# A change to a kernel

A Trainium2 kernel in raw Bass. Each change is traced through the code before it is run; then its result is given, and at the end why.

## The inputs

From the reference program:

~~~python
kernel_name = 'mk_gnn_preln_d4_gnn_r8_034a32'
~~~

The reference program's inputs, by name, type and shape:

~~~text
x: float32 [6250, 128]
src: int32 [100000]
dst: int32 [100000]
edge_attr_64: float32 [100000, 64]
edge_weight: float32 [100000]
edge_weight1: float32 [100000, 1]
L0_gnn_Wf1: float32 [1, 64]
L0_gnn_bf1: float32 [64]
L0_gnn_Wf2: float32 [64, 64]
L0_gnn_bf2: float32 [64]
L0_gnn_Wi1: float32 [128, 128]
L0_gnn_bi1: float32 [128]
L0_gnn_Wi2: float32 [128, 128]
L0_gnn_bi2: float32 [128]
L0_gnn_gamma: float32 [128]
L0_gnn_beta: float32 [128]
L0_gnn_mov_mean: float32 [128]
L0_gnn_mov_var: float32 [128]
L1_gnn_W: float32 [2, 128, 128]
L1_gnn_att_src: float32 [2, 128]
L1_gnn_att_dst: float32 [2, 128]
L1_gnn_bias: float32 [2, 128]
L1_gnn_gamma: float32 [2, 128]
L1_gnn_beta: float32 [2, 128]
L2_gnn_global_state: float32 [64]
L2_gnn_Wm1: float32 [128, 256]
L2_gnn_bm1: float32 [128]
L2_gnn_Wm2: float32 [128, 128]
L2_gnn_bm2: float32 [128]
L2_gnn_Wu1: float32 [128, 320]
L2_gnn_bu1: float32 [128]
L2_gnn_Wu2: float32 [128, 128]
L2_gnn_bu2: float32 [128]
L2_gnn_ln_g: float32 [128]
L2_gnn_ln_b: float32 [128]
L3_gnn_W: float32 [128, 128]
L3_gnn_att_src: float32 [8, 16]
L3_gnn_att_dst: float32 [8, 16]
L3_gnn_bias: float32 [128]
~~~

## The kernel

This version passes the check below. Parts that the changes do not touch are left out, as marked.

~~~python
from contextlib import ExitStack, contextmanager
import concourse.bass as bass
from concourse import mybir
F32 = mybir.dt.float32
I32 = mybir.dt.int32
BF16 = mybir.dt.bfloat16
ALU = mybir.AluOpType
ACT = mybir.ActivationFunctionType
AX = mybir.AxisListType
P = 128
N = 6250
E = 100000
D = 128
EA = 64
NF = 64
NODE_TILES = -(-N // P)
# ... lines 17 to 20 left out
FULL = N // P
REST = N - FULL * P
EP, EC = 128, 784
WHOLE = E // EP
SPILL = E - EP * WHOLE
G = 8
MAX_TILES = (E + NODE_TILES * (P - 1)) // P
NT = -(-MAX_TILES // (2 * G)) * 2 * G
ITERS = NT // (2 * G)
SLOTS = NT * P
# ... lines 31 to 36 stand in the diff
CH = EC // CHUNKS
CR = CH // (2 * SC)
RW = 72
R_DLOC, R_SRC, R_POS, R_W, R_SLOC = 64, 65, 66, 67, 68
AW = D + 8
# ... lines 42 to 48 left out
class Steps:
    def __init__(self, eng, sem, start=0):
        self.eng, self.sem, self.start, self.n = eng, sem, start, 0
    def then(self, ins):
        ins.then_inc(self.sem, 1)
        self.n += 1
        self.eng.wait_ge(self.sem, self.start + self.n)
def later(i):
    return not (isinstance(i, int) and i == 0)
def looped(eng, n, body):
    body(0, True)
    with eng.Fori(1, n) as i:
        body(i, False)
def gnn(nc, a, out):
    ctx = ExitStack()
    names = [0]
    def sem(name):
        names[0] += 1
        return nc.alloc_semaphore(name=f"{name}_{names[0]}")
    @contextmanager
    def stage_of_work():
        before = nc.snapshot_sems()
# ... lines 71 to 73 left out
    def dram(name, shape, dt=F32):
        return nc.dram_tensor(name, shape, dt, kind="Internal").ap()
    def sbuf(stack, name, shape, dt=F32):
        names[0] += 1
        return stack.enter_context(nc.sbuf_tensor(f"{name}_{names[0]}", shape, dt))
    rec_d = dram("edge_records", [SLOTS, RW])
# ... lines 80 to 85 stand in the diff
            return sbuf(ctx, name, shape, dt)
        bank = [ctx.enter_context(nc.psum_tensor(f"bank{i}", [P, 512], F32)) for i in range(8)]
        iota_row = sb("iota_row", [P, P])
# ... lines 89 to 91 left out
        src_ix = sb("src_ix", [P, NT + DEEP * G], I32)
        tile_of_d = sb("tile_of_d", [1, NTP], I32)
        acc_of_d = sb("acc_of_d", [1, NTP], I32)
        acc_of_s = sb("acc_of_s", [1, NTP], I32)
# ... lines 96 to 101 left out
        rows = [edge_buf[:, h * G * AW:(h + 1) * G * AW].rearrange("p (j w) -> p j w", j=G) for h in range(2)]
# ... lines 103 to 155 left out
        def setup():
# ... lines 157 to 175 left out
            row = [carve(acc_arena, [EP, EC], I32) for q in range(2)]
# ... lines 177 to 213 left out
            with stage_of_work():
                attr_in, meta_in, scattered = ([sem(f"{n}{h}") for h in range(2)] for n in ("attr_in", "meta_in", "scattered"))
                tick, cleared, root_asked, root_done, chunk_ready, chunk_steps, x_in, msgs_padded = (
                    sem(n) for n in ("tick", "cleared", "root_asked", "root_done", "chunk_ready", "chunk_steps", "x_in",
                                     "msgs_padded"))
                attr_v = a["edge_attr_64"][0:EP * WHOLE].rearrange("(p c) w -> p c w", c=WHOLE)
                spill_set = sem("spill_set")
# ... lines 221 to 224 left out
                nodes_in = sem("nodes_in")
                consts, pads, edges_in, weights_in, filled, steps_v, steps_p = (
                    sem("consts"), sem("pads"), sem("edges_in"), sem("weights_in"), sem("filled"),
                    sem("steps_v"), sem("steps_p"))
                loop_a, loop_b, loop_c, counts_ready, offs_in_psum = (
                    sem(n) for n in ("loop_a", "loop_b", "loop_c", "counts_ready", "offs_in_psum"))
                src_keys, sign_sums = sem("src_keys"), sem("sign_sums")
                filt_ready, cos_ready, upto_ready, upto_turned, reached_ready, tiles_counted = (
                    sem(n) for n in ("filt_ready", "cos_ready", "upto_ready", "upto_turned", "reached_ready", "tiles_counted"))
                tanh_ready, tanh_used = ([sem(f"{n}{h}") for h in range(2)] for n in ("tanh_ready", "tanh_used"))
                masked_s, slots_s, heads_in, att_ready, filter_taken = (
                    sem(n) for n in ("masked_s", "slots_s", "heads_in", "att_ready", "filter_taken"))
                wT_ready, wT_copied, cvec_ready, steps_a = sem("wT_ready"), sem("wT_copied"), sem("cvec_ready"), sem("steps_a")
                x_zero, bnv, bns = sem("x_zero"), sem("bnv"), sem("bns")
                NW = len(vec) + len(mat) + 7 + 9 + len(bias_row)
                with nc.Block() as block:
                    @block.sync
                    def _(sp):
# ... lines 243 to 271 left out
                        sp.dma_start(X[0:REST, FULL, :], a["x"][FULL * P:N, :]).then_inc(x_in, 16)
                        sp.wait_ge(pads, 1)
                        sp.dma_start(rec_d.rearrange("(k p j) w -> p k (j w)", p=P, j=G),
                                     pad_rec[:, :].unsqueeze(1).to_broadcast([P, NT // G, G * RW])).then_inc(filled, 16)
# ... lines 276 to 282 left out
                        def body(i, first):
                            if not isinstance(i, int):
                                pad_messages(i * part - part, part)
                            for h in range(2):
# ... lines 287 to 293 left out
                                else:
                                    sp.dma_start(rec[h][:, :, 0:EA],
                                                 attr_v[:, bass.ds((2 * i + h) * SC, SC), :]).then_inc(attr_in[h], 16)
# ... lines 297 to 341 left out
                        def body(i, first):
                            for h in range(2):
                                pool.wait_ge(loop_b, i * 12 + 8)
                                nc.gpsimd.tensor_tensor(cums[h][:, 1, :], cums[h][:, 1, :], eqs[h][:, 1, :], ALU.mult).then_inc(masked_s, 1)
                                pool.wait_ge(masked_s, i * 2 + h + 1)
                                if not (first and h == 0):
                                    pool.wait_ge(slots_s, i * 2 + h)
                                nc.gpsimd.tensor_tensor(pos[1][:, 0:CH], pos[1][:, 0:CH], cums[h][:, 1, :], ALU.add) \
                                    .then_inc(slots_s, 1)
# ... lines 351 to 372 left out
                        def body(i, first, last=False):
                            for h in range(2):
                                pe.wait_ge(tanh_ready[h], i * 2 + 2)
                                for q in range(2):
                                    ins = nc.tensor.matmul(bank[6 + q][0:EP, 0:EC // 2], diag[h][0:EP, 0:EP],
                                                           th[h][:, q * (EC // 2):(q + 1) * (EC // 2)],
                                                           start=first and h == 0, stop=last and h == 1)
                                ins.then_inc(tanh_used[h], 1)
# ... lines 381 to 416 left out
                    def _(act):
                        st = Steps(act, steps_a)
                        act.wait_ge(src_keys, 1)
                        def sign_round(i, first):
                            for h in range(2):
# ... lines 422 to 424 left out
                                nc.scalar.activation(equal[2 * h + 1], key[1], ACT.Sign, scale=-1.0,
                                                     bias=sign_at[:, bass.ds(b, 1)],
                                                     accum_out=signs[:, bass.ds(b + 1, 1)]).then_inc(sign_sums, 1)
                        looped(act, NB2 // 2, sign_round)
                        act.wait_ge(filt_ready, 1)
                        def body(i, first):
                            for h in range(2):
                                if not first:
                                    act.wait_ge(tanh_used[h], i)
                                f = i * 2 + h
                                nc.scalar.activation(diag[h], ident[:, :], ACT.Copy, scale=wf2_sum[:, bass.ds(f, 1)]) \
                                    .then_inc(tanh_ready[h], 1)
                                nc.scalar.activation(th[h], wt, ACT.Tanh, bias=fbias[0:EP, bass.ds(f, 1)],
                                                     scale=fscale[0:EP, bass.ds(f, 1)]).then_inc(tanh_ready[h], 1)
# ... lines 439 to 452 left out
                        def rounds(lo, hi):
                            def body(i, first):
                                for h in range(2):
                                    if first:
                                        act.wait_ge(cleared, 2)
                                    else:
                                        act.wait_ge(scattered[h], i * (16 * SC))
                                    nc.scalar.copy(rec[h][:, :, EA:EA + 5], meta[:, bass.ds((2 * i + h) * SC, SC), :]) \
                                        .then_inc(meta_in[h], 1)
                                    nc.scalar.copy(ixs[h], row[0][:, bass.ds((2 * i + h) * SC, SC)]).then_inc(meta_in[h], 1)
# ... lines 463 to 481 left out
                    def _(dve):
# ... lines 483 to 501 left out
                        def count_round(i, first):
                            for h in range(2):
# ... lines 504 to 506 left out
                                v.tensor_scalar(equal[2 * h], key[0], iota_row[0:EP, bass.ds(b, 1)], 0.0,
                                                ALU.is_equal, ALU.add, accum_out=count[0][:, bass.ds(b, 1)]).then_inc(loop_a, 1)
# ... lines 509 to 647 left out
        class Dense:
            def __init__(self, work, roots=0, on_pool=None):
                steps, pool_steps, pool_done, asked, done = (
                    sem(n) for n in ("dense_steps", "pool_steps", "pool_done", "asked", "done"))
# ... lines 652 to 685 left out
        def node_product(srcs, ws, after, before=None, normed=None, cols=D, w2=None, bias=None, store=None,
                         behind=None):
            k = len(srcs)
            norm_done, ready, turned, turned_sb, in_hid, hid_ready, prod, taken, steps, stored = (
                sem(n) for n in ("norm_done", "ready", "turned", "turned_sb", "in_hid", "hid_ready", "prod", "taken", "steps", "stored"))
            turns = 2 if k == 1 else 1
            dve_copies = normed is not None and before is None
            with nc.Block() as block:
# ... lines 694 to 717 left out
                if store:
                    @block.sync
                    def _(sp):
                        table, rows_out, words = store
# ... lines 722 to 733 left out
                def _(pe):
# ... lines 735 to 746 left out
                    def first(g):
# ... lines 748 to 804 left out
        def softplus_product(src, w1, bias, w2, before, after):
            flat = [t[:, :, :].rearrange("p b f -> p (b f)") for t in (XI, Y)]
            words = GN * P
            ready, turned, turned_sb, in_hid, z_out, absolute, exps, logs, halves, prod, taken, steps = (
                sem(n) for n in ("ready", "turned", "turned_sb", "in_hid", "z_out", "absolute", "exps", "logs", "halves",
                                 "prod", "taken", "steps"))
            half_groups = (0, NG // 2, NG)
            half = [slice(half_groups[n] * words, half_groups[n + 1] * words) for n in range(2)]
            with nc.Block() as block:
# ... lines 814 to 864 left out
                def _(act):
# ... lines 866 to 879 left out
                    for n in range(2):
                        nc.scalar.activation(flat[1][:, half[n]], flat[1][:, half[n]], ACT.Exp, bias=zero1[:, :], scale=-1.0) \
                            .then_inc(exps, 1)
                    for n in range(2):
                        act.wait_ge(exps, n + 1)
                        nc.scalar.activation(flat[1][:, half[n]], flat[1][:, half[n]], ACT.Ln, bias=one1[:, :]).then_inc(logs, 1)
        one1 = sb("one1", [P, 1])
        HALVES = ROUNDS * DEEP
        Yflat = Y[:, :, :].rearrange("p b f -> p (b f)")
# ... lines 889 to 894 stand in the diff
        adc = sb("adc", [P, NBP * 48], BF16)
        turned_buf = sb("turned_buf", [P, DEEP * G * P // 2])
        words = G * P // 2
# ... lines 898 to 904 stand in the diff
        def onehot(h, loc):
            return nc.vector.tensor_tensor(tiles_of_half(oh[h]), bank[4][:, 0:P].unsqueeze(1).to_broadcast([P, G, P]),
                                           loc.to_broadcast([P, G, P]), ALU.is_equal)
        sums = [ACC[:, :, :].rearrange("p b w -> p (b w)"), Hflat]
        def node_tiles(engine, tiles, n, halves=1):
            return nc.values_load_multi_w_load_instructions(
                tiles[0:1, bass.ds(n * G, halves * G)], engines=[engine], min_val=0,
                max_val=(NODE_TILES - 1) * (AW if tiles is not tile_of_d else 1),
                skip_runtime_bounds_check_because="setup cuts them at NODE_TILES - 1")[1]
        def known(n, least):
            return not isinstance(n, int) or n >= least
        class Places:
            def __init__(self, sets, per_bank):
                self.sets, self.per_bank, self.banks = sets, per_bank, -(-G // per_bank)
# ... lines 919 to 922 left out
        def sum_tiles(pe, n, q, places, onehots, messages, w, added):
            if known(n, places.sets):
# ... lines 925 to 931 left out
        def add_to(dve, n, q, places, accs, at, w, summed, signals, added):
            dve.wait_ge(summed, signals)
# ... lines 934 to 940 left out
        def layer0_dst_pass():
            rec_in, scaled, sent, kept, oh_out, turned_out = (
                [sem(f"{n}{h}") for h in range(2)] for n in ("rec_in", "scaled", "sent", "kept", "oh_out", "turned_out"))
            oh_ready, pe_done, ohT_ready, narrowed, psum_free = (
                sem(n) for n in ("oh_ready", "pe_done", "ohT_ready", "narrowed", "psum_free"))
            cleared = sem("cleared")
            fields = XI[:, :, :].rearrange("p b f -> p (b f)")[:, 0:NT * 5].rearrange("p (t k) -> p t k", k=5)
            rec_v = rec_d.rearrange("(k p j) w -> k p (j w)", p=P, j=G)
            with nc.Block() as block:
                @block.sync
                def _(sp):
                    def keep_onehots(i, h):
                        sp.wait_ge(oh_ready, 2 * i + h + 1)
                        sp.sem_inc(spt, 1)
# ... lines 955 to 957 left out
                        sp.sem_inc(spt, 1)
                        sp.dma_start(turned_d[bass.ds(2 * i + h, 1)].rearrange("k p w -> (k p) w"), ohbT[h]) \
                            .then_inc(turned_out[h], 16)
                    def body(i, first):
                        for h in range(2):
                            if not first:
                                sp.wait_ge(kept[h], i)
                                sp.sem_inc(spt, 1)
                            sp.dma_start(recs[h][:, :, :].rearrange("p j w -> p (j w)"),
                                         rec_v[bass.ds(2 * i + h, 1)].rearrange("k p w -> (k p) w")).then_inc(rec_in[h], 16)
                            if h:
                                keep_onehots(i, 0)
                            elif not first:
                                keep_onehots(i - 1, 1)
# ... lines 972 to 977 left out
                def _(dve):
                    def prepare(i, h):
                        t = i * 2 * G + h * G
                        dve.wait_ge(rec_in[h], i * 16 + 16)
                        nc.vector.tensor_copy(fields[:, bass.ds(t, G), :], recs[h][:, :, EA:EA + 5]).then_inc(kept[h], 1)
                        dve.wait_ge(kept[h], i + 1)
                        if later(i):
                            dve.wait_ge(pe_done, i * 2 + h - 1)
                            dve.wait_ge(oh_out[h], i * 16)
                        onehot(h, fields[:, bass.ds(t, G), 0:1]).then_inc(oh_ready, 1)
                    def finish(i, h):
# ... lines 989 to 996 left out
                        dve.wait_ge(pe_done, i * 2 + h + 2)
# ... lines 998 to 1004 left out
                    for h in range(2):
                        nc.vector.memset(rows[h][:, :, D:D + 8], 0.0).then_inc(cleared, 1)
# ... lines 1007 to 1011 left out
                    def body(i, last):
                        for h in range(2):
                            nh, step = ahead(h)
                            if not (last and h == 1):
                                prepare(i + step, nh)
                            finish(i, h)
# ... lines 1018 to 1026 left out
                def _(pe):
# ... lines 1028 to 1035 left out
                    def pick(i, h):
# ... lines 1037 to 1045 left out
                        ins.then_inc(pe_done, 1)
                    turn(0, 0).then_inc(pe_done, 1)
                    def body(i, last):
                        for h in range(2):
                            nh, step = ahead(h)
                            if not (last and h == 1):
                                turn(i + step, nh)
                            pick(i, h)
# ... lines 1054 to 1058 left out
                def _(act):
                    nc.scalar.copy(ACC[:, :, :], zero1[:, :].unsqueeze(2).to_broadcast([P, NBP, AW]))
                    def copy_turned(i, h):
                        if later(i):
                            act.wait_ge(turned_out[h], i * 16)
                        act.wait_ge(pe_done, i * 2 + h + 1)
                        for n in range(2):
                            at = slice(n * 512, n * 512 + 512)
                            nc.scalar.copy(ohT[h][:, at], bank[n][:, :]).then_inc(ohT_ready, 1)
                            nc.scalar.copy(ohbT[h][:, at], bank[n][:, :]).then_inc(narrowed, 1)
                    looped(act, ITERS, lambda i, first: [copy_turned(i, h) for h in range(2)])
                @block.gpsimd
                def _(pool):
                    with pool.Fori(0, ITERS) as i:
                        for h in range(2):
                            pool.wait_ge(scaled[h], i * 4 + 4)
                            pool.sem_inc(poolt, 1)
                            for j in range(G):
                                pool.indirect_dma_start(
                                    msg_d, bass.IndirectOffsetOnAxis(ap=ixr[h][:, j:j + 1], axis=0),
                                    rows[h][:, j, 0:MW], None, bounds_check=SLOTS - 1, oob_is_err=False).then_inc(sent[h], 16)
                    for h in range(2):
                        pool.wait_ge(sent[h], 16 * G * ITERS)
        gmax, gmax_all = sb("gmax", [P, 8]), sb("gmax_all", [P, 8])
        def layer0_src_pass():
# ... lines 1084 to 1090 stand in the diff
            sent_msgs = [t[:, q * G * MW:(q + 1) * G * MW] for t in places for q in range(t.shape[1] // (G * MW))][0:deep]
            by_tile = [m.rearrange("p (j w) -> p j w", w=MW) for m in sent_msgs]
            onehots = [oh[q % oh_deep] for q in range(deep)]
            rounds = HALVES // deep
            by_vector = deep - 1
            with nc.Block() as block:
                @block.sync
                def _(sp):
                    def body(i, first):
                        for q in range(deep):
                            n = i * deep + q
                            if not first:
                                sp.wait_ge(summed, n - deep + 1)
# ... lines 1104 to 1110 stand in the diff
                        for q in range(by_vector):
                            n = i * deep + q
                            if known(n, oh_deep):
                                pool.wait_ge(summed, n - oh_deep + 1)
                                pool.sem_inc(poolt, 1)
                            pool.wait_ge(msg_in[q], i * 16 + 16)
                            pool.sem_inc(poolt, 1)
                            nc.gpsimd.tensor_tensor(tiles_of_half(onehots[q]), iota_row[:, :].unsqueeze(1).to_broadcast([P, G, P]),
                                                    by_tile[q][:, :, D:D + 1].to_broadcast([P, G, P]), ALU.subtract) \
                                .then_inc(apart[q], 1)
                    looped(pool, rounds, body)
                    nc.gpsimd.memset(gmax[:, :], 0.0).then_inc(gmax_set, 1)
                    pool.wait_ge(gmax_set, 1)
                    pool.partition_all_reduce(gmax_all[:, :], gmax[:, :], P, bass.bass_isa.ReduceOp.max).then_inc(gmax_set, 1)
                    pool.wait_ge(gmax_set, 2)
                @block.scalar
                def _(act):
                    def body(i, first):
                        for q in range(by_vector):
                            act.wait_ge(apart[q], i + 1)
                            nc.scalar.activation(onehots[q], onehots[q], ACT.Abs, bias=zero1[:, :]).then_inc(distance[q], 1)
                            act.wait_ge(distance[q], i + 1)
                            nc.scalar.activation(onehots[q], onehots[q], ACT.Relu, bias=one1[:, :], scale=-1.0) \
                                .then_inc(oh_ready[q], 1)
                    looped(act, rounds, body)
                @block.vector
                def _(dve):
# ... lines 1138 to 1141 left out
                    def onehot_here(i, q):
                        dve.wait_ge(msg_in[q], i * 16 + 16)
                        dve.wait_ge(summed, i * deep + q - oh_deep + 1)
# ... lines 1145 to 1147 left out
                    def body(i, first):
                        for pair in range(deep // 2):
                            n = i * deep + 2 * pair
                            at = node_tiles(mybir.EngineType.DVE, acc_of_s, n, 2)
                            for k in range(2):
                                add_to(dve, n + k, 2 * pair + k, two_sets, sums, at[k * G:k * G + G], D, summed, n + k + 1, added)
                            if 2 * pair + 1 == by_vector - oh_deep:
                                onehot_here(i, by_vector)
                    looped(dve, rounds, body)
                @block.tensor
                def _(pe):
                    def body(i, first):
                        for q in range(deep):
                            n = i * deep + q
                            pe.wait_ge(oh_ready[q], i + 1)
                            sum_tiles(pe, n, q, two_sets, onehots[q], by_tile[q], D, added).then_inc(summed, 1)
# ... lines 1164 to 1176 stand in the diff
        def by_head(t, heads):
            return t[:, 0:NBP * heads].rearrange("p (b k) -> p b k", k=heads)
        def each_half(eng, body):
            for q in range(DEEP):
                body(0, q, q)
            with eng.Fori(1, ROUNDS - 1) as r:
                for q in range(DEEP):
# ... lines 1184 to 1189 stand in the diff
            w, c = D + heads, D // heads
            ad, ps_self, as3 = by_head(a_dst, heads), by_head(den, heads), H[:, :, D:D + heads]
# ... lines 1192 to 1195 left out
            maxed, reduced, asked, exped, parts_ready = (
                sem(n) for n in ("maxed", "reduced", "asked", "exped", "parts_ready"))
# ... lines 1198 to 1218 left out
                return bank[q % 2][:, 384:384 + G * heads].rearrange("p (j k) -> p j k", k=heads)
            rows_in, ix_ready, oh_in, turned_in = ([sem(f"{n}{q}") for q in range(DEEP)] for n in
# ... lines 1221 to 1226 stand in the diff
                    def load(r, q, n):
                        if isinstance(n, int) and n == 2:
                            sp.wait_ge(parts_ready, 1)
                        if known(n, DEEP):
                            sp.wait_ge(pe_done, n - DEEP + 1)
                            sp.sem_inc(spt, 1)
                        sp.dma_start(ohbT[q], turned_d[bass.ds(n, 1)].rearrange("k p w -> (k p) w")).then_inc(turned_in[q], 16)
                        if known(n, DEEP):
# ... lines 1235 to 1256 stand in the diff
                            dve.wait_ge(probs, (n - 1) * exps)
                        zz = z[q % 2][:, :, 0:heads]
# ... lines 1259 to 1262 left out
                        st.then(nc.vector.tensor_tensor(zz, ring[q][:, :, D:w], ps[:, :, 0:heads], ALU.add))
# ... lines 1264 to 1266 left out
                        if known(n, 1):
                            add_sums(dve, n - 1, q - 1, two_sets, sums[0:1], acc_of_d, w, pe_done, n + 1, added)
                        if heads > 1:
                            dve.wait_ge(probs, (n + 1) * exps)
                            split = "p j (k c) -> p j k c"
                            nc.vector.tensor_tensor(ring[q][:, :, 0:D].rearrange(split, c=c),
# ... lines 1273 to 1279 stand in the diff
                    for q in range(DEEP):
                        copy_index(0, q, ix_ready)
# ... lines 1282 to 1285 left out
                    def half(r, q, n):
                        act.wait_ge(logits, n + 1)
                        if heads > 1:
                            nc.scalar.activation(weights(q), z[q % 2][:, :, 0:heads], ACT.Exp, bias=zero1[:, :]) \
                                .then_inc(probs, 1)
                        nc.scalar.activation(ring[q][:, :, D:w], z[q % 2][:, :, 0:heads], ACT.Exp, bias=zero1[:, :]) \
                            .then_inc(probs, 1)
                        if heads == 1:
                            act.wait_ge(probs, n + 1)
                            for j in range(G):
                                ins = nc.scalar.activation(ring[q][:, j, 0:D], ring[q][:, j, 0:D], ACT.Copy,
                                                           scale=ring[q][:, j, D:D + 1])
                            ins.then_inc(msg_ready, 1)
                        copy_index(r + 1, q, ix_ready)
                    each_half(act, half)
                @block.tensor
                def _(pe):
                    def pick(r, q, n):
                        at = node_tiles(mybir.EngineType.PE, tile_of_d, n)
                        pe.wait_ge(turned_in[q], r * 16 + 16)
                        for j in range(G):
                            ins = nc.tensor.matmul(picks(q)[:, j * 6 * heads:(j + 1) * 6 * heads],
                                                   ohbT[q][:, j * P:j * P + P], adc[:, bass.ds(at[j] * (6 * heads), 6 * heads)],
# ... lines 1309 to 1312 left out
                    pick(0, 1, 1).then_inc(pe_done, 1)
                    def half(r, q, n):
                        pe.wait_ge(*((msg_ready, n + 1) if heads > 1 else (logits, n + 1)))
                        if exists(n + 2):
                            pick(r + (q + 2) // DEEP, (q + 2) % DEEP, n + 2)
                        pe.wait_ge(oh_in[q], r * 16 + 16)
                        pe.wait_ge(msg_ready, n + 1)
                        sum_tiles(pe, n, q, two_sets, oh[q], ring[q], w, added).then_inc(pe_done, 1)
                    each_half(pe, half)
        def mlp_pass(table, meanwhile):
            w = D + 1
# ... lines 1324 to 1338 stand in the diff
                        h = q % 2
                        if known(n, 2):
                            sp.wait_ge(edge_done, n - 2 if known(n, 4) else 1)
                            sp.sem_inc(spt, 1)
                        sp.dma_start(recs[h][:, :, :].rearrange("p j w -> p (j w)"),
                                     rec_v[bass.ds(n, 1)].rearrange("k p w -> (k p) w")).then_inc(rec_in[h], 16)
                        if known(n, DEEP):
# ... lines 1346 to 1356 stand in the diff
                            nc.vector.tensor_tensor(hv, hv, bank[2 + k][:, :].rearrange("p (j f) -> p j f", f=D),
                                                    ALU.add).then_inc(added_rows, 1)
                        if known(n, 1):
                            add_sums(dve, n - 1, q - 1, one_set, sums[0:1], acc_of_d, w, summed, n, added)
                    for q in range(DEEP):
# ... lines 1362 to 1368 stand in the diff
                    def copy_attr(n, q):
                        if known(n, 1):
                            act.wait_ge(edge_done, n)
# ... lines 1372 to 1375 left out
                    for q in range(DEEP):
                        copy_index(0, q, ix_ready)
                    copy_attr(0, 0)
                    copy_attr(1, 1)
                    def half(r, q, n):
                        act.wait_ge(added_rows, n * 2 + 2)
                        nc.scalar.activation(ring[q][:, :, 0:D], ring[q][:, :, 0:D], ACT.Relu, bias=zero1[:, :]) \
                            .then_inc(hid_ready, 1)
                        copy_index(r + 1, q, ix_ready)
                        if exists(n + 2):
                            copy_attr(n + 2, q)
                    each_half(act, half)
                @block.tensor
                def _(pe):
                    for q in range(DEEP):
                        pe.wait_ge(ones_in[q], 1)
                    def turn_attr(r, q, n):
# ... lines 1393 to 1396 left out
                        pe.sem_inc(pe_tick, 1)
# ... lines 1398 to 1413 left out
                    def half(r, q, n):
                        if exists(n + 2):
                            turn_attr(r + (q + 2) // DEEP, (q + 2) % DEEP, n + 2)
                        if exists(n + 1):
                            edge_part(q + 1, n + 1).then_inc(edge_done, 1)
                        pe.wait_ge(oh_in[q], r * 16 + 16)
                        pe.wait_ge(hid_ready, n + 1)
                        sum_tiles(pe, n, q, one_set, oh[q], ring[q], w, added).then_inc(summed, 1)
                    each_half(pe, half)
        def gat_product(l, heads, table, normed, before=None):
# ... lines 1424 to 1461 left out
        def norm_into_x(t, gamma):
            norm_done, steps, asked, done = (sem(n) for n in ("norm_done", "steps", "asked", "done"))
# ... lines 1464 to 1560 left out
        with stage_of_work():
# ... lines 1562 to 1566 left out
            written, steps = sem("written"), sem("steps")
            parts = [slice(n * GN * 3, (n + 1) * GN * 3) for n in range(3)] + [slice(GN * 9, NBP)]
            part_ready = [sem(f"part_ready{n}") for n in range(4)]
# ... lines 1570 to 1573 left out
            with nc.Block() as block:
# ... lines 1575 to 1581 left out
                def _(sp):
                    for n, tiles in enumerate(parts):
                        whole = min(tiles.stop, FULL)
                        sp.wait_ge(part_ready[n], 1)
                        sp.dma_start(out[tiles.start * P:whole * P, :].rearrange("(b p) f -> p b f", p=P),
                                     X[:, tiles.start:whole, :]).then_inc(written, 16)
                    sp.dma_start(out[FULL * P:N, :], X[0:REST, FULL, :]).then_inc(written, 16)
                    sp.wait_ge(written, 16 * (len(parts) + 1))
def kernel(**inputs):
# ... lines 1591 to 1595 left out
    arrays, args = {}, {}
    for name, value in inputs.items():
# ... lines 1598 to 1601 left out
        args[name] = nc.dram_tensor(f"in_{name}_dram", v.shape, _mybir.dt.from_np(v.dtype), kind="ExternalInput").ap()
# ... lines 1603 to 1606 left out
~~~

## The check

Each version is built for the chip and then run in the instruction-level simulator with its race detector on. The run must end, and the outputs must be finite and agree with the reference within bounds. A version can fail by a data race, a semaphore race, a deadlock, NaN or inf, wrong values, a read of memory that it has not written, or a refusal by the build. The simulator fills memory that was never written with NaN and refuses most reads of bytes that still belong to an earlier tile.

## Change 1, to the kernel above

~~~diff
--- before.py
+++ after.py
@@ -31,6 +31,8 @@
 NTP = NT + G
 DEEP = 4
 ROUNDS = ITERS * 2 // DEEP
+SPANS = ROUNDS // 2
+SPAN = 2 * DEEP
 SC = 14
 CHUNKS = 7
 NO_NODE = 63 * P
@@ -80,6 +82,8 @@
     msg_d = dram("layer0_messages", [SLOTS, MW])
     oh_d = dram("onehots", [NT // G, P, G * P])
     turned_d = dram("onehots_turned", [NT // G, P, G * P], BF16)
+    named_d = dram("rows_named", [SPANS, P], I32)
+    staged_d = dram("rows_staged", [SPANS, P, D + 8])
     tab_d = [dram(f"node_table{i}", [NBP * P, w]) for i, w in enumerate((D + 1, D + 1, D, D + 8))]
     with ctx:
         def sb(name, shape, dt=F32):
@@ -889,6 +893,7 @@
         oh = [Yflat[:, q * G * P:(q + 1) * G * P] for q in range(DEEP)]
         ohT = [oh[2 + h] for h in range(2)]
         ixr = [sb(f"ixr{q}", [P, G], I32) for q in range(DEEP)]
+        named = sb("named", [1, P], I32)
         ring = rows + [Yflat[:, 4 * G * P + h * G * AW:4 * G * P + (h + 1) * G * AW].rearrange("p (j w) -> p j w", j=G)
                        for h in range(DEEP - 2)]
         z = [sb(f"z{h}", [P, G, 8]) for h in range(2)]
@@ -898,7 +903,7 @@
         ohbT = [turned_buf[:, q * words:(q + 1) * words].bitcast(BF16) for q in range(DEEP)]
         attrT = [turned_buf[0:EA, h * G * P:(h + 1) * G * P] for h in range(2)]
         pk = sb("pk", [P, G, 16])
-        poolt, spt = sem("pool_tick"), sem("sync_tick")
+        poolt, spt, dvet = sem("pool_tick"), sem("sync_tick"), sem("vector_tick")
         Hflat = H[:, :, :].rearrange("p b w -> p (b w)")
         def tiles_of_half(t):
             return t.rearrange("p (j n) -> p j n", j=G)
@@ -1084,7 +1089,7 @@
             deep, oh_deep = 8, 4
             msg_in, apart, distance, oh_ready = ([sem(f"{n}{q}") for q in range(deep)] for n in
                                                  ("msg_in", "apart", "distance", "oh_ready"))
-            gmax_set = sem("gmax_set")
+            gmax_set, named_out = sem("gmax_set"), sem("named_out")
             summed, added, odd_cleared, iota_in_psum = (sem(n) for n in ("summed", "added", "odd_cleared", "iota_in_psum"))
             msg_v = msg_d.rearrange("(k p j) w -> k p (j w)", p=P, j=G)
             places = [XI[:, :, :].rearrange("p b f -> p (b f)"), edge_buf[:, :]]
@@ -1104,7 +1109,10 @@
                                 sp.sem_inc(spt, 1)
                             sp.dma_start(sent_msgs[q], msg_v[bass.ds(n, 1)].rearrange("k p w -> (k p) w")) \
                                 .then_inc(msg_in[q], 16)
+                    last_tiles = src_ix[:, 0:NT].rearrange("p (s t) -> p s t", s=SPANS)[:, :, SPAN * G - 1]
+                    sp.dma_start(named_d.rearrange("s p -> p s"), last_tiles, allow_slow_non_contiguous=True).then_inc(named_out, 16)
                     looped(sp, rounds, body)
+                    sp.wait_ge(named_out, 16)
                 @block.gpsimd
                 def _(pool):
                     def body(i, first):
@@ -1164,13 +1172,66 @@
                     looped(pe, rounds, body)
         def copy_index(r, q, ix_ready):
             nc.scalar.copy(ixr[q][:, :], src_ix[:, bass.ds((r * DEEP + q) * G, G)]).then_inc(ix_ready[q], 1)
-        def gather_rows(pool, r, q, first, table, w, summed, signals, ix_ready, rows_in):
+        def gather_spans(pool, *args):
+            def two_rounds(i, first):
+                for k in range(2):
+                    for q in range(DEEP):
+                        tiles = G - 1 if k == 1 and q == DEEP - 1 and not first else G
+                        gather_rows(pool, i * 2 + k, q, first and k == 0, tiles, *args)
+            looped(pool, SPANS, two_rounds)
+        class NamedRows:
+            def __init__(self, sp, table, w, handed):
+                self.sp, self.table, self.w, self.handed = sp, table, w, handed
+                self.staged, self.named_in = sem("staged"), [sem(f"named_in{h}") for h in range(2)]
+            def read_names(self, i, h):
+                at = slice(h * P // 2, (h + 1) * P // 2)
+                self.sp.dma_start(named[0:1, at], named_d[bass.ds(i, 1), at]).then_inc(self.named_in[h], 16)
+            def stage(self, i, m, more):
+                rows, h = P // SPAN, m * 2 // SPAN
+                if m % (SPAN // 2) == 0:
+                    self.sp.wait_ge(self.named_in[h], i * 16 + 16)
+                    self.sp.sem_inc(spt, 1)
+                for first in range(m * rows, (m + 1) * rows, G):
+                    at = nc.values_load_multi_w_load_instructions(
+                        named[0:1, first:first + G], engines=[mybir.EngineType.SP], min_val=0, max_val=N - 1,
+                        skip_runtime_bounds_check_because="they are the edges' sources or a pad's row, both under N")[1]
+                    for j in range(G):
+                        self.sp.dma_start(staged_d[bass.ds(i + 1, 1), first + j, 0:self.w],
+                                          self.table[bass.ds(at[j], 1), 0:self.w]).then_inc(self.staged, 16)
+                if more and (m + 1) % (SPAN // 2) == 0:
+                    self.read_names(i + 2, h)
+            def deliver(self, i, ring_free, least):
+                self.sp.wait_ge(ring_free, least)
+                self.sp.sem_inc(spt, 1)
+                self.sp.dma_start(ring[DEEP - 1][:, G - 1, 0:self.w],
+                                  staged_d[bass.ds(i, 1), :, 0:self.w].rearrange("k p w -> (k p) w")) \
+                    .then_inc(self.handed, 16)
+            def with_loads(self, load, ring_free, signals):
+                def span(i, stages, more):
+                    for m in range(SPAN):
+                        n = i * SPAN + m
+                        load(i * 2 + m // DEEP, m % DEEP, n)
+                        if m == 0 and known(i, 1):
+                            self.sp.wait_ge(self.staged, i * (16 * P))
+                            self.sp.sem_inc(spt, 1)
+                        if stages:
+                            self.stage(i, m, more)
+                    if known(i, 1):
+                        self.deliver(i, ring_free, n - DEEP + signals)
+                for h in range(2):
+                    self.read_names(1, h)
+                span(0, True, True)
+                with self.sp.Fori(1, SPANS - 2) as i:
+                    span(i, True, True)
+                span(SPANS - 2, True, False)
+                span(SPANS - 1, False, False)
+        def gather_rows(pool, r, q, first, tiles, table, w, summed, signals, ix_ready, rows_in):
             if not first:
                 pool.wait_ge(summed, r * DEEP + q - DEEP + signals)
                 pool.sem_inc(poolt, 1)
             pool.wait_ge(ix_ready[q], r + 1)
             pool.sem_inc(poolt, 1)
-            for j in range(G):
+            for j in range(tiles):
                 pool.indirect_dma_start(ring[q][:, j, 0:w], None, table,
                                         bass.IndirectOffsetOnAxis(ap=ixr[q][:, j:j + 1], axis=0)).then_inc(rows_in[q], 16)
         a_dst, den = sb("a_dst", [P, NBP * 8]), sb("den", [P, NBP * 8])
@@ -1184,6 +1245,25 @@
                     body(r, q, r * DEEP + q)
             for q in range(DEEP):
                 body(ROUNDS - 1, q, (ROUNDS - 1) * DEEP + q)
+        def each_half_of_spans(eng, body):
+            def span(i):
+                for m in range(SPAN):
+                    body(i * 2 + m // DEEP, m % DEEP, i * SPAN + m, i, m)
+            span(0)
+            with eng.Fori(1, SPANS - 1) as i:
+                span(i)
+            span(SPANS - 1)
+        def wait_rows(dve, rows_in, handed, r, q, i, m):
+            tile = 16
+            if q < DEEP - 1 or not known(i, 1):
+                dve.wait_ge(rows_in[q], r * (tile * G) + tile * G)
+                return
+            dve.sem_inc(dvet, 1)
+            dve.wait_ge(rows_in[q], i * (tile * (2 * G - 1)) + (tile * 2 * G if m == SPAN - 1 else tile * (G + 1)))
+            dve.sem_inc(dvet, 1)
+            if m == SPAN - 1:
+                dve.wait_ge(handed, i * 16)
+                dve.sem_inc(dvet, 1)
         def exists(n):
             return not isinstance(n, int) or n < HALVES
         def gat_pass(table, heads, meanwhile):
@@ -1221,6 +1301,7 @@
                                                    ("rows_in", "ix_ready", "oh_in", "turned_in"))
             pe_done, logits, probs, msg_ready, zst, added, node_steps = (
                 sem(n) for n in ("pe_done", "logits", "probs", "msg_ready", "zst", "added", "node_steps"))
+            handed = sem("handed")
             with nc.Block() as block:
                 @block.sync
                 def _(sp):
@@ -1235,22 +1316,21 @@
                             sp.wait_ge(pe_done, n - DEEP + 2)
                             sp.sem_inc(spt, 1)
                         sp.dma_start(oh[q], oh_d[bass.ds(n, 1)].rearrange("k p w -> (k p) w")).then_inc(oh_in[q], 16)
-                    each_half(sp, load)
+                    NamedRows(sp, table, w, handed).with_loads(load, pe_done, 2)
                 @block.gpsimd
                 def _(pool):
                     pool.wait_ge(maxed, 1)
                     pool.partition_all_reduce(gmax_all[:, 0:heads], gmax[:, 0:heads], P, bass.bass_isa.ReduceOp.max) \
                         .then_inc(reduced, 1)
-                    looped(pool, ROUNDS, lambda r, first: [gather_rows(pool, r, q, first, table, w, pe_done, 2, ix_ready, rows_in)
-                                                           for q in range(DEEP)])
+                    gather_spans(pool, table, w, pe_done, 2, ix_ready, rows_in)
                 @block.vector
                 def _(dve):
                     then = Steps(dve, node_steps).then
                     bounds_and_parts(dve, nc.vector, then)
                     dve.wait_ge(exped, 2)
                     meanwhile(nc.vector, then)
-                    def half(r, q, n):
-                        dve.wait_ge(rows_in[q], r * (16 * G) + 16 * G)
+                    def half(r, q, n, i, m):
+                        wait_rows(dve, rows_in, handed, r, q, i, m)
                         if not known(n, 1):
                             dve.wait_ge(pe_done, 1)
                         if known(n, 2):
@@ -1273,7 +1353,7 @@
                                                     ring[q][:, :, 0:D].rearrange(split, c=c),
                                                     weights(q).unsqueeze(3).to_broadcast([P, G, heads, c]),
                                                     ALU.mult).then_inc(msg_ready, 1)
-                    each_half(dve, half)
+                    each_half_of_spans(dve, half)
                     add_sums(dve, HALVES - 1, DEEP - 1, two_sets, sums[0:1], acc_of_d, w, pe_done, HALVES + 1, added)
                 @block.scalar
                 def _(act):
@@ -1324,15 +1404,14 @@
             rows_in, ix_ready, ones_in, oh_in = ([sem(f"{n}{q}") for q in range(DEEP)] for n in
                                                  ("rows_in", "ix_ready", "ones_in", "oh_in"))
             rec_in = [sem(f"rec_in{h}") for h in range(2)]
-            pe_tick, node_steps = sem("pe_tick"), sem("node_steps")
+            pe_tick, node_steps, handed = sem("pe_tick"), sem("node_steps"), sem("handed")
             first_turn, edge_done, at_ready, added_rows, hid_ready, summed, added = (
                 sem(n) for n in ("first_turn", "edge_done", "at_ready", "added_rows", "hid_ready", "summed", "added"))
             rec_v = rec_d.rearrange("(k p j) w -> k p (j w)", p=P, j=G)
             with nc.Block() as block:
                 @block.gpsimd
                 def _(pool):
-                    looped(pool, ROUNDS, lambda r, first: [gather_rows(pool, r, q, first, table, D, summed, 1, ix_ready, rows_in)
-                                                           for q in range(DEEP)])
+                    gather_spans(pool, table, D, summed, 1, ix_ready, rows_in)
                 @block.sync
                 def _(sp):
                     def load(r, q, n):
@@ -1346,11 +1425,11 @@
                             sp.wait_ge(summed, n - DEEP + 1)
                             sp.sem_inc(spt, 1)
                         sp.dma_start(oh[q], oh_d[bass.ds(n, 1)].rearrange("k p w -> (k p) w")).then_inc(oh_in[q], 16)
-                    each_half(sp, load)
+                    NamedRows(sp, table, D, handed).with_loads(load, summed, 1)
                 @block.vector
                 def _(dve):
-                    def half(r, q, n):
-                        dve.wait_ge(rows_in[q], r * (16 * G) + 16 * G)
+                    def half(r, q, n, i, m):
+                        wait_rows(dve, rows_in, handed, r, q, i, m)
                         dve.wait_ge(edge_done, n + 1)
                         for k in range(2):
                             hv = ring[q][:, 4 * k:4 * k + 4, 0:D]
@@ -1362,7 +1441,7 @@
                         nc.vector.memset(ring[q][:, :, D:D + 8], 1.0).then_inc(ones_in[q], 1)
                         dve.wait_ge(ones_in[q], 1)
                     meanwhile(nc.vector, Steps(dve, node_steps).then)
-                    each_half(dve, half)
+                    each_half_of_spans(dve, half)
                     add_sums(dve, HALVES - 1, DEEP - 1, one_set, sums[0:1], acc_of_d, w, summed, HALVES, added)
                 @block.scalar
                 def _(act):
~~~

### Trace

1. Hunks in order.
 - Constants: SPANS and SPAN.
 - DRAM: `named_d`, `staged_d`. SBUF: `named` [1, 128] int32. Semaphore: `dvet`.
 - `layer0_src_pass`: semaphore `named_out`, one DMA from `src_ix` to `named_d`, a final wait.
 - `gather_spans`, class `NamedRows` (semaphores `staged`, `named_in0/1`), and `gather_rows` with a `tiles` count.
 - `each_half_of_spans`, `wait_rows`.
 - `gat_pass` and `mlp_pass`: semaphore `handed`; SP, Pool and DVE loops replaced by the span forms.

2. Sizes. NODE_TILES = 49, MAX_TILES = 106223 // 128 = 829, NT = 832, ITERS = 52, ROUNDS = 26, HALVES = 104. SPANS = 13 and SPAN = 8, so 13 * 8 = 104 halves, with no remainder. A span has 64 tiles, and `SPAN * G - 1` is 63, its last tile: half m = 7, j = 7. That is q = 3, matching `ring[DEEP - 1][:, G - 1, ...]`.

3. Who writes `named_d`? `last_tiles` is [128, 13], its element (p, s) is `src_ix[p, 64s + 63]`; the destination view "s p -> p s" is also [128, 13]. This is 1664 one-element runs over 128 partitions, about 104 per engine, far under the 65,535 descriptors that the Trainium skill's DMA page allows. `sp.wait_ge(named_out, 16)` ends the SP stream, so all of it has landed before the block ends. The writer of `src_ix` is in left-out lines; in this block XI serves as message storage, and no printed line writes `src_ix`. Rows 1 to 12 are read later and all 13 are written.

4. Names in SBUF. Is `named` overwritten while still needed? `rows` = 16; m = 0..3 uses rows 0..63 (h = 0) and m = 4..7 uses 64..127 (h = 1). The refill of half 0 is issued at m = 3 after its last register load, half 1 at m = 7. The loads and the refill's issue are on SP in that order, and the loaded values feed the row DMAs issued before the refill. So the refill follows the reads.
 Counts: before span 0 each `named_in[h]` has one read issued (16), and span 0 waits 0 * 16 + 16. Span 0 issues row 2, total 32; span 1 waits 32. Span 10 reads row 12, total 12 * 16 = 192; span 11 waits 192 and reads no more. Each wait asks for everything issued, so no later DMA can fill the count.

5. Staging. Span i writes `staged_d[i + 1]`, for i = 0..11, rows 1..12. Each span issues 128 DMAs of 16, that is 2048. The wait in span i is at m = 0, before `self.stage` there, and asks `i * (16 * P)`: 2048 for i = 1, 12288 for i = 6, 24576 for i = 12. The issued totals then are the same numbers. Since the DMA page warns that completions are not FIFO, an exact total is what is needed, and it is present. Span 12's wait also drains all of them before the pass ends, so the next pass's rewriting of `staged_d` meets no open write.

6. Does staging read a finished table? SP starts it behind a wait on `named_in[0]`, which has no connection to the table. In `mlp_pass` Pool's first gather waits only on `ix_ready`, which ACT raises after copying `src_ix`; that has no connection to the table either. The store's own waits are in left-out lines of `node_product`, and no printed line puts a table write in the same block.

7. Index range and shapes. `self.table[bass.ds(at[j], 1), 0:self.w]` is [1, w], as is its destination. w is D + heads in the GAT pass and D in the MLP; `staged_d` has D + 8 columns. Deliver reads [128, w] with only columns 0:w, all staged for 128 rows. The values' bound N - 1 rests on setup's lines, which are left out.

8. Delivery. For span i it waits `n - DEEP + signals` with n = 8i + 7. For GAT, i = 1: n = 15, `pe_done` ≥ 13. One increment comes from the initial pick, then one per half's sum, so half 11 done gives 1 + 12 = 13. Half 11 is the previous user of `ring[3]`. For MLP: `summed` ≥ 12, half 11 done. PE's sum follows DVE's and ACT's writes of that half, so all uses of the slot are over. Pool writes j = 0..6 of the same ring entry at the same time, which are other bytes.
 Could SP hang there? `load` for n = 15 has already waited for the same count before its `oh` DMA, and half 11 needs loads issued earlier. SP's delivery for half 15 then follows only `self.stage` for m = 7, which waits on no semaphore. No cycle appears.

9. Pool counts. `tiles` is 7 only for k = 1, q = 3, past the first span. `rows_in[3]` after span 0: 2 * 128 = 256. Each later span adds 128 + 112 = 240. Entering span i: 240i + 16.
 - m = 3 wait: 240i + 144; issued 240i + 16 + 128. Equal.
 - m = 7 wait: 240i + 256; issued 240i + 144 + 112. Equal.
 For i = 12 the last wait is 3136, and the total is 256 + 12 * 240 = 3136. Can m = 7's gathers fill m = 3's wait? They need half m = 3's sum first, which comes after that DVE wait. `handed` gains 16 per span from span 1, and DVE asks `i * 16`: 16 at i = 1, 192 at i = 12, exact.
 For q < 3 the old formula stands with r = 2i + m // 4: r runs 0..25.

10. `gather_rows` guard: `first and k == 0` skips the wait for round 0 only; round 1 waits `4 + q - 4 + signals`, integers. `ixr[q]` is rewritten by ACT after `logits` or `added_rows`, which follow DVE's `rows_in` wait, so the shortened gather has read its index by then.

11. DVE loop: n = 8i + m visits 0..103 in order, and q = m % 4 equals n % 4. SP's `load` still meets integer n == 2 in span 0, so `parts_ready` is still waited for. The added `sem_inc(dvet, 1)` only separates waits, and nobody waits on `dvet`.

12. Space and legality. `named` adds 512 bytes per partition; the total cannot be formed. Four more semaphores per pass likewise cannot be summed. SP loads 8 values at a time, as DVE and PE do through `node_tiles`, which takes 16 on DVE. Every new transfer is DRAM or SBUF, same dtype on both sides, from SP.

13. Forecast. The riskiest new access is the delivery into `ring[3][:, 7]`, closed by `self.sp.wait_ge(ring_free, least)` before it and `dve.wait_ge(handed, i * 16)` after it. All counts agree at first, middle and last spans. The remaining doubt is space, registers and the left-out index range. The version is expected to pass.

Verdict before the run: it passes the check (chance of passing: 80 in 100).

### Result

The version passed the check.

## Why change 1 passed

A near version failed with a semaphore race:

~~~text
SemaphoreRace: SP (I-8311) waits for semaphore $140 staged_242 >= 2048, which can be met by SP (I-5815) (incremented it to 16), SP (I-5820) (incremented it to 32), SP (I-5825) (incremented it to 48), SP (I-5830) (incremented it to 64), SP (I-5835) (incremented it to 80), SP (I-5840) (incremented it to 96), SP (I-5845) (incremented it to 112), SP (I-5850) (incremented it to 128), SP (I-5872) (incremented it to 144), SP (I-5877) (incremented it to 160), SP (I-5882) (incremented it to 176), SP (I-5887) (incremented it to 192), SP (I-5892) (incremented it to 208), SP (I-5897) (incremented it to 224), SP (I-5902) (incremented it to 240), SP (I-5907) (incremented it to 256), SP (I-5931) (increment [cut]
~~~

From that version to this one (the hunks that bear on the fault; 10 others are left out):

~~~diff
--- before.py
+++ after.py
@@ -1191,4 +1191,5 @@
                 if m % (SPAN // 2) == 0:
                     self.sp.wait_ge(self.named_in[h], i * 16 + 16)
+                    self.sp.sem_inc(spt, 1)
                 for first in range(m * rows, (m + 1) * rows, G):
                     at = nc.values_load_multi_w_load_instructions(
@@ -1201,10 +1202,9 @@
                     self.read_names(i + 2, h)
             def deliver(self, i, ring_free, least):
-                self.sp.wait_ge(self.staged, i * (16 * P))
                 self.sp.wait_ge(ring_free, least)
                 self.sp.sem_inc(spt, 1)
                 self.sp.dma_start(ring[DEEP - 1][:, G - 1, 0:self.w],
                                   staged_d[bass.ds(i, 1), :, 0:self.w].rearrange("k p w -> (k p) w")) \
-                    .then_inc(self.rows_in[DEEP - 1], 16)
+                    .then_inc(self.handed, 16)
             def with_loads(self, load, ring_free, signals):
                 def span(i, stages, more):
@@ -1212,4 +1212,7 @@
                         n = i * SPAN + m
                         load(i * 2 + m // DEEP, m % DEEP, n)
+                        if m == 0 and known(i, 1):
+                            self.sp.wait_ge(self.staged, i * (16 * P))
+                            self.sp.sem_inc(spt, 1)
                         if stages:
                             self.stage(i, m, more)
~~~

The easiest place to break is the wait for the staged rows. Span `i` issues 128 row DMAs of 16 each, 2048 in all, on the one semaphore `staged`, and the next span issues more on it. The wait for 2048 is sound only if each increment of the next span is ordered after the wait or after the increments that the wait counts.

The near version put `self.sp.wait_ge(self.staged, i * (16 * P))` in `deliver`, which `span` calls after its eight halves. In span 1 the calls to `self.stage` had by then issued another 2048, so up to 4096 could be counted towards a wait for 2048. The message reports that wait, `staged_242 >= 2048`, as one that many SP increments can meet; its list is cut, so the later span's increments are likely, not shown, among them.

This version waits in `with_loads` under `if m == 0 and known(i, 1):`, before that span's `self.stage`. The issued total then equals the wait: 2048 at `i` = 1, 24576 at `i` = 12. The rule is the DMA page's: completions are not FIFO, and two DMAs in flight on one semaphore can fill each other's count.

The edit also moves the delivery from `rows_in[DEEP - 1]`, which Pool's gathers increment, to `handed`, and adds `sem_inc` lines between waits. That message does not test those edits separately.

On a chip. No chip run of this version is shown, and a pass in the simulator leaves that open.

The trace in hindsight. The forecast was right. Step 5 decided it: it placed the wait at m = 0 before `self.stage` and matched 2048, 12288 and 24576 to the totals issued; these recount correctly, as do step 9's 240i + 144, 240i + 256 and 3136.

Step 11 says that "The added `sem_inc(dvet, 1)` only separates waits" without asking why the separation is needed, which is a gap and not an error.

Steps 3, 6 and 7 rested on left-out lines: the writer of `src_ix`, the table's stores and the range under N. Step 12 left space and semaphores unsummed. The pass settles these for the build and the simulator.

To carry over. When a loop issues many DMAs on one semaphore and waits for a running total, check that the wait stands before the next trip's first DMA on it, so the total asked equals the total issued, or that the next trip's increments are ordered after the counted ones.
